# A change to a kernel

A Trainium2 kernel in raw Bass. Each change is traced through the code before it is run; then its result is given, and at the end why.

## The inputs

From the reference program:

~~~python
kernel_name = 'mk_dlrm_tower_d1_rec_r8_e80de9'
~~~

The reference program's inputs, by name, type and shape:

~~~text
dense_ctx: float32 [1024, 16]
ids: int32 [1024, 32]
tbl_0: float32 [125000, 64]
tbl_1: float32 [125000, 64]
tbl_2: float32 [1000, 64]
tbl_3: float32 [1000, 64]
tbl_4: float32 [1250, 64]
tbl_5: float32 [125000, 64]
tbl_6: float32 [12500, 64]
tbl_7: float32 [1250, 64]
tbl_8: float32 [1250, 64]
tbl_9: float32 [1000, 64]
tbl_10: float32 [12500, 64]
tbl_11: float32 [1250, 64]
tbl_12: float32 [1250, 64]
tbl_13: float32 [1000, 64]
tbl_14: float32 [1000, 64]
tbl_15: float32 [1000, 64]
tbl_16: float32 [1250, 64]
tbl_17: float32 [12500, 64]
tbl_18: float32 [1000, 64]
tbl_19: float32 [1250, 64]
tbl_20: float32 [12500, 64]
tbl_21: float32 [1000, 64]
tbl_22: float32 [12500, 64]
tbl_23: float32 [1000, 64]
tbl_24: float32 [1250, 64]
tbl_25: float32 [1000, 64]
tbl_26: float32 [1000, 64]
tbl_27: float32 [12500, 64]
tbl_28: float32 [1000, 64]
tbl_29: float32 [1250, 64]
tbl_30: float32 [1000, 64]
tbl_31: float32 [1000, 64]
W_top1: float32 [544, 512]
b_top1: float32 [512]
W_top2: float32 [512, 256]
b_top2: float32 [256]
W_top3: float32 [256, 1]
L0_rec_kernels: float32 [496, 64, 64]
~~~

## The kernel

This version passes the check below.

~~~python
import concourse.bass as bass
from concourse import mybir
from contextlib import ExitStack
PART = 128
B = 1024
F = 32
D = 64
NF = F // 2
DENSE = 16
H1, H2 = 512, 256
HB = 512
HALVES = B // HB
BT = HB // PART
GROUP = 4
ROWS = 32
PER_Z = GROUP * (ROWS // 2)
DENSE_ROW = 8
def tile_order():
    order = []
    for i in range(F - 2, -1, -1):
        ms = list(range((i + 1) // 2, NF))
        order += [(i, m) for m in (ms if i % 2 else ms[::-1])]
    return order
TILES = tile_order()
UNITS = len(TILES) // 2
for _u in range(UNITS):
    if TILES[2 * _u][1] > TILES[2 * _u + 1][1]:
        TILES[2 * _u], TILES[2 * _u + 1] = TILES[2 * _u + 1], TILES[2 * _u]
Z_TILES = len(TILES) // PER_Z + 1
K_COLS = len(TILES) * PART
K_CHUNK = 1024
K_CHUNKS = K_COLS // K_CHUNK
TILES_A_CHUNK = K_CHUNK // PART
def z_row(t):
    g = t // GROUP
    return t // PER_Z, ROWS * (t % GROUP) + 2 * (g % (ROWS // 2))
def build(nc, ids, tables, kmat, dense_t, w1, b1, w2, b2, w3, out):
    fp32, fp32r, i32 = mybir.dt.float32, mybir.dt.float32r, mybir.dt.int32
    ALU, ACT = mybir.AluOpType, mybir.ActivationFunctionType
    T_SLOTS = 3
    P_SLOTS = 4
    X_SLOTS = 8
    XA_SLOTS = 2
    PAIR_ROWS = 2 * D
    N1, N2 = H1 // PART, H2 // PART
    z_dram = nc.dram_tensor("z_scratch", (Z_TILES, PART, B), fp32, kind="Internal").ap()
    with ExitStack() as ctx:
        def sb(name, shape, dt=fp32):
            return ctx.enter_context(nc.sbuf_tensor(name, shape, dt))
        def sem(name):
            return ctx.enter_context(nc.semaphore(name))
        k_split = sb("k_split", [PART, K_COLS], fp32r)
        x2 = sb("x2", [PART, NF, HB])
        prod = sb("prod", [PART, P_SLOTS, 2 * HB])
        x_high = sb("x_high", [PART, XA_SLOTS, HB], fp32r)
        x_low = sb("x_low", [PART, XA_SLOTS, HB], fp32r)
        x_nat = sb("x_nat", [PART, X_SLOTS, BT, PAIR_ROWS])
        x_dup = sb("x_dup", [PART, BT, 2, D])
        z_out = sb("z_out", [PART, HB])
        ids_all = sb("ids_all", [PART, HALVES * BT * F], i32)
        ids_now = sb("ids_now", [PART, BT * F], i32)
        ident = sb("ident", [PART, PART])
        SEL0 = ROWS - 2
        select = sb("select", [PART, SEL0 + ROWS])
        b1_sb = sb("b1_sb", [PART, N1])
        b2_sb = sb("b2_sb", [PART, N2])
        w3_sb = sb("w3_sb", [PART, N2])
        t_ps = ctx.enter_context(nc.psum_tensor("t_ps", [PART, T_SLOTS, 2 * HB], fp32))
        z_ps = ctx.enter_context(nc.psum_tensor("z_ps", [PART, HB], fp32))
        xt_ps = ctx.enter_context(nc.psum_tensor("xt_ps", [PART, HB], fp32))
        w_flat = x_nat[:, :, :, :].rearrange("p s b c -> p (s b c)")
        w1_sb = w_flat[:, 0:Z_TILES * H1].rearrange("p (k n) -> p k n", n=H1)
        w2_sb = w_flat[:, Z_TILES * H1:Z_TILES * H1 + N1 * H2].rearrange("p (k n) -> p k n", n=H2)
        x2_flat = x2[:, :, :].rearrange("p m b -> p (m b)")
        z_sb = x2_flat[:, 0:Z_TILES * B].rearrange("p (k b) -> p k b", b=B)
        p_flat = prod[:, :, :].rearrange("p s b -> p (s b)")
        x2_left = x2_flat[:, Z_TILES * B:]
        h1_sb = [f[:, 0:N1 * HB].rearrange("p (n b) -> p n b", b=HB) for f in (p_flat, x2_left)]
        y_sb = p_flat[0:1, (N1 + N2) * HB:(N1 + N2) * HB + B]
        h2_sb = [f[:, N1 * HB:(N1 + N2) * HB].rearrange("p (n b) -> p n b", b=HB) for f in (p_flat, x2_left)]
        s_small = sem("small_loaded")
        s_kraw = [sem(f"k_raw_loaded{n}") for n in range(P_SLOTS)]
        s_khigh = sem("k_high_ready")
        s_klow = sem("k_low_ready")
        s_const = sem("constants_ready")
        s_ids = sem("ids_now_ready")
        s_pairs = sem("pool_went_on")
        s_gather = [[sem(f"gathered{n}_{r}") for r in range(2)] for n in range(X_SLOTS)]
        s_dup = sem("x_dup_ready")
        s_xt = sem("x_transposed")
        s_x2 = sem("x2_ready")
        s_xlow = sem("x_low_ready")
        s_main = sem("t_ready")
        s_prod = sem("prod_ready")
        s_sum = sem("sums_done")
        s_xsum = sem("x_sums_done")
        s_zout = sem("z_out_ready")
        s_zstore = sem("z_stored")
        s_zfree = sem("z_out_free")
        s_weights = sem("weights_loaded")
        s_zload = sem("z_loaded")
        s_layer = sem("layer_outputs_in_psum")
        s_act = sem("layer_outputs_in_sbuf")
        s_out = sem("out_stored")
        DUP_CREDIT = 2 * X_SLOTS
        XT_CREDIT = 1
        PROD_CREDIT = T_SLOTS
        SUM_CREDIT = P_SLOTS // 2
        XSUM_CREDIT = 1
        ZOUT_CREDIT = 2
        ZFREE_CREDIT = 1
        SUMS = len(TILES) // GROUP
        SUMS_A_Z = PER_Z // GROUP
        SPLITS = F - 1
        LAST_Z = Z_TILES - 1
        units_until = {i: max(n for n, (j, _) in enumerate(TILES) if j == i) // 2 + 1 for i in range(F - 1)}
        first_unit = {i: min(n for n, (j, _) in enumerate(TILES) if j == i) // 2 for i in range(F - 1)}
        plan = []
        prepped, summed = F, 0
        for u in range(UNITS):
            i_now = min(TILES[2 * u][0], TILES[2 * u + 1][0])
            own = [n for n, (i, _) in enumerate(TILES) if i == i_now]
            while prepped > i_now:
                prepped -= 1
                plan.append(("feature", prepped))
            plan.append(("unit", u))
            if i_now > 0 and prepped == i_now and 2 * u + 1 >= own[len(own) // 2]:
                prepped -= 1
                plan.append(("feature", prepped))
            if u % 2 == 0 and u >= 2:
                plan.append(("sum", summed))
                summed += 1
            if u == UNITS - 5:
                plan.append(("embedding sums", 0))
        while summed < SUMS:
            plan.append(("sum", summed))
            summed += 1
        z_order = []
        for what, n in plan:
            if what == "sum" and n % SUMS_A_Z == SUMS_A_Z - 1:
                z_order.append(n // SUMS_A_Z)
            elif what == "embedding sums":
                z_order.append(LAST_Z)
        LAYERS = [(1, hb, n) for hb in range(HALVES) for n in range(N1)]
        LAYERS += [(2, hb, n) for hb in range(HALVES) for n in range(N2)]
        LAYERS += [(3, hb, 0) for hb in range(HALVES)]
        BANKS = 2 * T_SLOTS
        def bank(q):
            return t_ps[:, q % BANKS // 2, q % 2 * HB:q % 2 * HB + HB]
        block = ctx.enter_context(nc.Block())
        @block.sync
        def _(sp):
            sp.dma_start(ids_all[:, :], ids).then_inc(s_small, 16)
            for slot in range(P_SLOTS):
                for half in range(2):
                    sp.dma_start(prod[D * half:D * half + D, slot, :], kmat[slot]).then_inc(s_kraw[slot], 16)
            sp.dma_start(b1_sb[:, :], b1).then_inc(s_small, 16)
            sp.dma_start(b2_sb[:, :], b2).then_inc(s_small, 16)
            sp.dma_start(w3_sb[:, :], w3).then_inc(s_small, 16)
            with sp.Fori(1, K_CHUNKS // P_SLOTS) as r:
                for slot in range(P_SLOTS):
                    sp.wait_ge(s_klow, r * P_SLOTS + (slot + 1 - P_SLOTS))
                    src = kmat[bass.ds(r * P_SLOTS + slot, 1)].rearrange("c p n -> (c p) n")
                    for half in range(2):
                        sp.dma_start(prod[D * half:D * half + D, slot, :], src).then_inc(s_kraw[slot], 16)
            with sp.Fori(0, HALVES) as h:
                for n, zt in enumerate(z_order):
                    sp.wait_ge(s_zout, h * Z_TILES + (n + 1 + ZOUT_CREDIT))
                    sp.dma_start(z_dram[zt][:, bass.ds(h * HB, HB)], z_out[:, :]).then_inc(s_zstore, 16)
                    sp.wait_ge(s_zstore, h * (16 * Z_TILES) + 16 * (n + 1))
                    sp.sem_inc(s_zfree, 1)
            sp.wait_ge(s_dup, HALVES * F + DUP_CREDIT)
            sp.dma_start(w1_sb, w1).then_inc(s_weights, 16)
            sp.dma_start(w2_sb, w2).then_inc(s_weights, 16)
            sp.wait_ge(s_prod, HALVES * UNITS + PROD_CREDIT)
            sp.wait_ge(s_xsum, HALVES + XSUM_CREDIT)
            for zt in range(LAST_Z):
                sp.dma_start(z_sb[:, zt, :], z_dram[zt]).then_inc(s_zload, 16)
            lo, hi = DENSE_ROW, DENSE_ROW + DENSE
            sp.dma_start(z_sb[0:lo, LAST_Z, :], z_dram[LAST_Z][0:lo, :]).then_inc(s_zload, 16)
            sp.dma_start(z_sb[lo:hi, LAST_Z, :], dense_t).then_inc(s_zload, 16)
            sp.dma_start(z_sb[hi:PART, LAST_Z, :], z_dram[LAST_Z][hi:PART, :]).then_inc(s_zload, 16)
            sp.wait_ge(s_act, len(LAYERS))
            sp.dma_start(out, y_sb[:, :]).then_inc(s_out, 16)
            sp.wait_ge(s_out, 16)
        @block.gpsimd
        def _(pool):
            nc.gpsimd.memset(ident[:, :], 0.0).then_inc(s_const, 1)
            nc.gpsimd.memset(select[:, :], 0.0).then_inc(s_const, 1)
            pool.wait_ge(s_small, 64)
            nc.gpsimd.tensor_copy(ids_now[:, :], ids_all[:, 0:BT * F]).then_inc(s_ids, 1)
            pool.wait_ge(s_const, 2)
            nc.gpsimd.affine_select(out=ident[:, :], in_=ident[:, :], compare_op=ALU.not_equal, fill=1.0,
                                    base=0, pattern=[[-1, PART]], channel_multiplier=1).then_inc(s_const, 1)
            pool.wait_ge(s_const, 3)
            nc.gpsimd.memset(select[0:D, SEL0:SEL0 + 1], 1.0).then_inc(s_const, 1)
            pool.wait_ge(s_const, 4)
            nc.gpsimd.memset(select[D:PART, SEL0 + 1:SEL0 + 2], 1.0).then_inc(s_const, 1)
            pool.sem_inc(s_dup, DUP_CREDIT)
            pool.sem_inc(s_xt, XT_CREDIT)
            pool.sem_inc(s_prod, PROD_CREDIT)
            pool.sem_inc(s_sum, SUM_CREDIT)
            pool.sem_inc(s_xsum, XSUM_CREDIT)
            pool.sem_inc(s_zout, ZOUT_CREDIT)
            pool.sem_inc(s_zfree, ZFREE_CREDIT)
            with pool.Fori(0, HALVES) as h:
                pool.wait_ge(s_ids, h + 1)
                pool.sem_inc(s_pairs, 1)
                for n in range(NF):
                    m, slot = NF - 1 - n, n % X_SLOTS
                    pool.wait_ge(s_dup, h * F + 2 * (n + 1))
                    pool.sem_inc(s_pairs, 1)
                    for r in (1, 0):
                        f = 2 * m + r
                        for bt in range(BT):
                            nc.gpsimd.indirect_dma_start(
                                x_nat[:, slot, bt, D * r:D * r + D], None, tables[f],
                                bass.IndirectOffsetOnAxis(ap=ids_now[:, bt * F + f:bt * F + f + 1], axis=0),
                            ).then_inc(s_gather[slot][r], 16)
                for slot in range(X_SLOTS):
                    for r in range(2):
                        pool.wait_ge(s_gather[slot][r], (h + 1) * (16 * BT * NF // X_SLOTS))
                        pool.sem_inc(s_pairs, 1)
                nc.gpsimd.tensor_copy(ids_now[:, :], ids_all[:, bass.ds((HALVES - 1 - h) * (BT * F), BT * F)])\
                    .then_inc(s_ids, 1)
        @block.scalar
        def _(act):
            with act.Fori(0, K_CHUNKS // P_SLOTS) as r:
                for slot in range(P_SLOTS):
                    act.wait_ge(s_kraw[slot], (r + 1) * 32)
                    nc.scalar.activation(k_split[:, bass.ds((r * P_SLOTS + slot) * K_CHUNK, K_CHUNK)],
                                         prod[:, slot, :], ACT.Copy).then_inc(s_khigh, 1)
            with act.Fori(0, HALVES) as h:
                def feature(i):
                    m, slot = i // 2, (NF - 1 - i // 2) % X_SLOTS
                    act.wait_ge(s_gather[slot][i % 2],
                                h * (16 * BT * NF // X_SLOTS) + 16 * BT * ((NF - 1 - m) // X_SLOTS + 1))
                    act.wait_ge(s_xt, h * F + (F - 1 - i + XT_CREDIT))
                    rows = x_nat[:, slot, :, D * (i % 2):D * (i % 2) + D]
                    nc.scalar.activation(x_dup[:, :, :, :], rows.unsqueeze(2).broadcast_to([PART, BT, 2, D]),
                                         ACT.Copy).then_inc(s_dup, 1)
                    if i < F - 1:
                        if i + 2 < F - 1:
                            act.wait_ge(s_main, h * UNITS + units_until[i + 2])
                        act.wait_ge(s_xt, h * F + (F - i + XT_CREDIT))
                        nc.scalar.activation(x_high[:, i % XA_SLOTS, :], xt_ps[:, :], ACT.Copy)
                    else:
                        act.wait_ge(s_prod, h * UNITS + PROD_CREDIT)
                        act.wait_ge(s_xsum, h + XSUM_CREDIT)
                        act.wait_ge(s_xt, h * F + (F - i + XT_CREDIT))
                    rows = slice(D * (i % 2), D * (i % 2) + D)
                    nc.scalar.activation(x2[rows, i // 2, :], xt_ps[rows, :], ACT.Copy).then_inc(s_x2, 1)
                def z_tile(n, src):
                    act.wait_ge(s_zfree, h * Z_TILES + (n + ZFREE_CREDIT))
                    nc.scalar.activation(z_out[:, :], src[:, :], ACT.Copy).then_inc(s_zout, 1)
                n = 0
                for what, k in plan:
                    if what == "feature":
                        feature(k)
                    elif what == "sum" and k % SUMS_A_Z == SUMS_A_Z - 1:
                        act.wait_ge(s_sum, h * SUMS + (k + 1 + SUM_CREDIT))
                        z_tile(n, z_ps)
                        n += 1
                    elif what == "embedding sums":
                        act.wait_ge(s_xsum, h + (1 + XSUM_CREDIT))
                        z_tile(n, xt_ps)
                        n += 1
            act.wait_ge(s_small, 64)
            for q, (layer, hb, n) in enumerate(LAYERS):
                act.wait_ge(s_layer, q + 1)
                if layer == 1:
                    nc.scalar.activation(h1_sb[hb][:, n, :], bank(q), ACT.Relu, bias=b1_sb[:, n:n + 1]).then_inc(s_act, 1)
                elif layer == 2:
                    nc.scalar.activation(h2_sb[hb][:, n, :], bank(q), ACT.Relu, bias=b2_sb[:, n:n + 1]).then_inc(s_act, 1)
                else:
                    nc.scalar.activation(y_sb[0:1, hb * HB:hb * HB + HB], bank(q)[0:1, :], ACT.Copy).then_inc(s_act, 1)
        @block.vector
        def _(dve):
            with dve.Fori(0, K_CHUNKS // P_SLOTS) as r:
                for slot in range(P_SLOTS):
                    dve.wait_ge(s_khigh, r * P_SLOTS + (slot + 1))
                    low = k_split[D:PART, bass.ds((r * P_SLOTS + slot) * K_CHUNK, K_CHUNK)]
                    nc.vector.tensor_tensor(low, prod[D:PART, slot, :], low.bitcast(fp32), ALU.subtract).then_inc(s_klow, 1)
            with dve.Fori(0, HALVES) as h:
                waiting = []
                def low_part():
                    i = waiting.pop(0)
                    dve.wait_ge(s_x2, h * F + (F - i))
                    nc.vector.tensor_tensor(x_low[:, i % XA_SLOTS, :], xt_ps[:, :],
                                            x_high[:, i % XA_SLOTS, :].bitcast(fp32), ALU.subtract).then_inc(s_xlow, 1)
                for what, k in plan:
                    if what == "feature" and k < F - 1:
                        if waiting:
                            low_part()
                        waiting.append(k)
                    if what != "unit":
                        continue
                    (ia, ma), (ib, mb) = TILES[2 * k], TILES[2 * k + 1]
                    if waiting and waiting[0] >= min(ia, ib):
                        low_part()
                    dve.wait_ge(s_main, h * UNITS + (k + 1))
                    if k == first_unit[min(ia, ib)]:
                        dve.wait_ge(s_x2, h * F + (F - min(ia, ib)))
                    if k % 2 == 0:
                        dve.wait_ge(s_sum, h * SUMS + (k // 2 + 1))
                    if ma == mb:
                        xj = x2[:, ma:ma + 1, :].broadcast_to([PART, 2, HB])
                    else:
                        xj = x2[:, ma:mb + 1, :]
                    view = lambda t: t.rearrange("p (t b) -> p t b", b=HB)
                    nc.vector.tensor_tensor(view(prod[:, k % P_SLOTS, :]), view(t_ps[:, k % T_SLOTS, :]), xj,
                                            ALU.mult).then_inc(s_prod, 1)
                    if waiting:
                        low_part()
        @block.tensor
        def _(pe):
            pe.wait_ge(s_const, 5)
            with pe.Fori(0, HALVES) as h:
                def feature(i):
                    pe.wait_ge(s_dup, h * F + (F - i + DUP_CREDIT))
                    if i == F - 1:
                        pe.wait_ge(s_zout, h * Z_TILES + 1)
                    else:
                        pe.wait_ge(s_x2, h * F + (F - 1 - i))
                        if i < F - 2:
                            pe.wait_ge(s_xlow, h * SPLITS + (F - 2 - i))
                    for bt in range(BT):
                        last = nc.tensor.transpose(xt_ps[:, bt * PART:bt * PART + PART],
                                                   x_dup[:, bt, :, :].rearrange("p r d -> p (r d)"), ident[:, :])
                    last.then_inc(s_xt, 1)
                def unit(u):
                    pe.wait_ge(s_prod, h * UNITS + max(u + 1, PROD_CREDIT))
                    for t in (2 * u, 2 * u + 1):
                        i, m = TILES[t]
                        if u == first_unit[i]:
                            pe.wait_ge(s_xlow, h * SPLITS + (F - 1 - i))
                        if t % TILES_A_CHUNK == 0:
                            pe.wait_ge(s_klow, t // TILES_A_CHUNK + 1)
                        dst = t_ps[:, u % T_SLOTS, t % 2 * HB:t % 2 * HB + HB]
                        weights = k_split[:, t * PART:t * PART + PART]
                        nc.tensor.matmul(dst, weights, x_high[:, i % XA_SLOTS, :], start=True, stop=False)
                        last = nc.tensor.matmul(dst, weights, x_low[:, i % XA_SLOTS, :], start=False, stop=True)
                    last.then_inc(s_main, 1)
                def selector(k):
                    return select[:, SEL0 - 2 * k:SEL0 - 2 * k + ROWS]
                def sum_round(g):
                    pe.wait_ge(s_prod, h * UNITS + (2 * g + 2 + PROD_CREDIT))
                    k = g % SUMS_A_Z
                    if g == 0:
                        pe.wait_ge(s_zout, h * Z_TILES + ZOUT_CREDIT)
                    elif k == 0:
                        pe.wait_ge(s_zout, h * Z_TILES + (z_order.index(g // SUMS_A_Z - 1) + 1 + ZOUT_CREDIT))
                    for c in range(GROUP):
                        u = 2 * g + c // 2
                        last = nc.tensor.matmul(z_ps[ROWS * c:ROWS * c + ROWS, :], selector(k),
                                                prod[:, u % P_SLOTS, c % 2 * HB:c % 2 * HB + HB],
                                                start=(k == 0), stop=(k == SUMS_A_Z - 1))
                    last.then_inc(s_sum, 1)
                def embedding_sums():
                    pe.wait_ge(s_x2, h * F + F)
                    pe.wait_ge(s_xlow, h * SPLITS + SPLITS)
                    for m in range(NF):
                        k, c = m // GROUP, m % GROUP
                        last = nc.tensor.matmul(xt_ps[ROWS * c:ROWS * c + ROWS, :], selector(k), x2[:, m, :],
                                                start=(k == 0), stop=(k == NF // GROUP - 1))
                    last.then_inc(s_xsum, 1)
                steps = {"feature": feature, "unit": unit, "sum": sum_round, "embedding sums": lambda _: embedding_sums()}
                for what, k in plan:
                    steps[what](k)
            pe.wait_ge(s_weights, 32)
            pe.wait_ge(s_zload, 16 * (Z_TILES + 2))
            pe.wait_ge(s_prod, HALVES * UNITS + PROD_CREDIT)
            need = {2: N1, 3: N2}
            for q, (layer, hb, n) in enumerate(LAYERS):
                ready = q - BANKS + 1
                if layer > 1:
                    ready = max(ready, 1 + max(p for p, (la, b, _) in enumerate(LAYERS) if (la, b) == (layer - 1, hb)))
                if ready > 0:
                    pe.wait_ge(s_act, ready)
                lots, rows = {1: (Z_TILES, PART), 2: (N1, PART), 3: (N2, 1)}[layer]
                for k in range(lots):
                    if layer == 1:
                        w, x = w1_sb[:, k, n * PART:n * PART + PART], z_sb[:, k, hb * HB:hb * HB + HB]
                    elif layer == 2:
                        w, x = w2_sb[:, k, n * PART:n * PART + PART], h1_sb[hb][:, k, :]
                    else:
                        w, x = w3_sb[:, k:k + 1], h2_sb[hb][:, k, :]
                    last = nc.tensor.matmul(bank(q)[0:rows, :], w, x, start=(k == 0), stop=(k == lots - 1))
                last.then_inc(s_layer, 1)
def kernel(**inputs):
    import numpy as np
    import concourse.bacc as bacc
    from concourse.bass_utils import run_bass_kernel_spmd
    given = {k: np.asarray(v) for k, v in inputs.items()}
    pair = {}
    for i in range(F):
        for j in range(i + 1, F):
            pair[i, j] = len(pair)
    kernels = given["L0_rec_kernels"]
    kmat = np.zeros((len(TILES), D, 2, D), kernels.dtype)
    w_top1 = given["W_top1"]
    w1 = np.zeros((Z_TILES, PART, H1), w_top1.dtype)
    for t, (i, m) in enumerate(TILES):
        zt, row = z_row(t)
        for r in range(2):
            if 2 * m + r > i:
                p = pair[i, 2 * m + r]
                kmat[t, :, r] = kernels[p]
                w1[zt, row + r] = w_top1[F + p]
    for f in range(F):
        m = f // 2
        w1[-1, ROWS * (m % GROUP) + 2 * (m // GROUP) + f % 2] = w_top1[f]
    w1[-1, DENSE_ROW:DENSE_ROW + DENSE] = w_top1[F + len(pair):]
    kmat = kmat.reshape(K_CHUNKS, TILES_A_CHUNK, D, PART).transpose(0, 2, 1, 3).reshape(K_CHUNKS, D, K_CHUNK)
    arrays = {
        "ids": given["ids"].reshape(HALVES * BT, PART, F).transpose(1, 0, 2).reshape(PART, -1),
        "kmat": kmat,
        "dense_t": given["dense_ctx"].T,
        "w1": w1.transpose(1, 0, 2),
        "b1": given["b_top1"].reshape(-1, PART).T,
        "w2": given["W_top2"].reshape(-1, PART, H2).transpose(1, 0, 2),
        "b2": given["b_top2"].reshape(-1, PART).T,
        "w3": given["W_top3"].reshape(-1, PART).T,
        **{f"tbl_{f}": given[f"tbl_{f}"] for f in range(F)},
    }
    arrays = {f"in_{k}": np.ascontiguousarray(v) for k, v in arrays.items()}
    nc = bacc.Bacc("TRN2", target_bir_lowering=False, num_devices=1)
    aps = {k[3:]: nc.dram_tensor(k, a.shape, mybir.dt.from_np(a.dtype), kind="ExternalInput").ap()
           for k, a in arrays.items()}
    out = nc.dram_tensor("out_y", (1, B), mybir.dt.float32, kind="ExternalOutput").ap()
    tables = [aps.pop(f"tbl_{f}") for f in range(F)]
    build(nc, tables=tables, out=out, **aps)
    result = run_bass_kernel_spmd(nc, [arrays], core_ids=[0])
    return result.results[0]["out_y"].reshape(B, 1)
~~~

## The check

Each version is built for the chip and then run in the instruction-level simulator with its race detector on. The run must end, and the outputs must be finite and agree with the reference within bounds. A version can fail by a data race, a semaphore race, a deadlock, NaN or inf, wrong values, a read of memory that it has not written, or a refusal by the build. The simulator fills memory that was never written with NaN and refuses most reads of bytes that still belong to an earlier tile.

## Change 1, to the kernel above

~~~diff
--- before.py
+++ after.py
@@ -70,14 +70,20 @@
         xt_ps = ctx.enter_context(nc.psum_tensor("xt_ps", [PART, HB], fp32))
         w_flat = x_nat[:, :, :, :].rearrange("p s b c -> p (s b c)")
         w1_sb = w_flat[:, 0:Z_TILES * H1].rearrange("p (k n) -> p k n", n=H1)
-        w2_sb = w_flat[:, Z_TILES * H1:Z_TILES * H1 + N1 * H2].rearrange("p (k n) -> p k n", n=H2)
-        x2_flat = x2[:, :, :].rearrange("p m b -> p (m b)")
-        z_sb = x2_flat[:, 0:Z_TILES * B].rearrange("p (k b) -> p k b", b=B)
-        p_flat = prod[:, :, :].rearrange("p s b -> p (s b)")
-        x2_left = x2_flat[:, Z_TILES * B:]
-        h1_sb = [f[:, 0:N1 * HB].rearrange("p (n b) -> p n b", b=HB) for f in (p_flat, x2_left)]
-        y_sb = p_flat[0:1, (N1 + N2) * HB:(N1 + N2) * HB + B]
-        h2_sb = [f[:, N1 * HB:(N1 + N2) * HB].rearrange("p (n b) -> p n b", b=HB) for f in (p_flat, x2_left)]
+        w2_sb = w_flat[:, Z_TILES * H1:Z_TILES * H1 + N1 * H2]
+        h1_sb = prod[:, :, :].rearrange("p s (t b) -> p (s t) b", b=HB)
+        h2_sb = x2[:, 0:HALVES * N2, :]
+        y_sb = x2[0:1, HALVES * N2:HALVES * N2 + HALVES, :]
+        def parts(at, n):
+            return k_split[:, at:at + n], k_split[:, at + n:at + 2 * n]
+        at_z = 2 * Z_TILES * H1
+        at_w2 = at_z + 2 * HALVES * Z_TILES * HB
+        at_h1 = at_w2 + 2 * N1 * H2
+        w1_parts = [parts(2 * k * H1, H1) for k in range(Z_TILES)]
+        z_parts = [[parts(at_z + 2 * (hb * Z_TILES + k) * HB, HB) for k in range(Z_TILES)] for hb in range(HALVES)]
+        w2_parts = parts(at_w2, N1 * H2)
+        h1_parts = [parts(at_h1 + 2 * q * HB, HB) for q in range(HALVES * N1)]
+        MLP_COLS = at_h1 + 2 * HALVES * N1 * HB
         s_small = sem("small_loaded")
         s_kraw = [sem(f"k_raw_loaded{n}") for n in range(P_SLOTS)]
         s_khigh = sem("k_high_ready")
@@ -98,7 +104,11 @@
         s_zstore = sem("z_stored")
         s_zfree = sem("z_out_free")
         s_weights = sem("weights_loaded")
-        s_zload = sem("z_loaded")
+        s_zload = [sem(f"z_loaded{hb}") for hb in range(HALVES)]
+        s_high = sem("mlp_operands_high")
+        s_low = sem("mlp_operands_low")
+        s_h1high = sem("h1_high")
+        s_h1low = sem("h1_low")
         s_layer = sem("layer_outputs_in_psum")
         s_act = sem("layer_outputs_in_sbuf")
         s_out = sem("out_stored")
@@ -127,7 +137,7 @@
             if i_now > 0 and prepped == i_now and 2 * u + 1 >= own[len(own) // 2]:
                 prepped -= 1
                 plan.append(("feature", prepped))
-            if u % 2 == 0 and u >= 2:
+            if u % 2 == 1 and u >= 3:
                 plan.append(("sum", summed))
                 summed += 1
             if u == UNITS - 5:
@@ -141,12 +151,28 @@
                 z_order.append(n // SUMS_A_Z)
             elif what == "embedding sums":
                 z_order.append(LAST_Z)
+        Z_KEPT = z_order[-1]
+        z_loads = [(0, zt) for zt in z_order] + [(1, zt) for zt in z_order[:-1]]
+        z_slot = {key: NF - 1 - n for n, key in enumerate(z_loads)}
+        def x2_free(m):
+            return max(u for u in range(UNITS) if m in (TILES[2 * u][1], TILES[2 * u + 1][1])) + 1
+        def z_raw(hb, zt):
+            return x2[:, z_slot[hb, zt], :] if (hb, zt) in z_slot else z_out[:, :]
+        SPLIT = [x for zt in z_order for x in (("w1", 0, zt), ("z", 0, zt))]
+        SPLIT += [("w2", 0, 0)] + [("z", 1, zt) for zt in z_order]
+        def split_operands(kind, hb, k):
+            if kind == "w1":
+                return w1_sb[:, k, :], w1_parts[k]
+            if kind == "w2":
+                return w2_sb, w2_parts
+            return z_raw(hb, k), z_parts[hb][k]
         LAYERS = [(1, hb, n) for hb in range(HALVES) for n in range(N1)]
         LAYERS += [(2, hb, n) for hb in range(HALVES) for n in range(N2)]
         LAYERS += [(3, hb, 0) for hb in range(HALVES)]
-        BANKS = 2 * T_SLOTS
+        BANKS = 2 * T_SLOTS + 2
         def bank(q):
-            return t_ps[:, q % BANKS // 2, q % 2 * HB:q % 2 * HB + HB]
+            q = q % BANKS
+            return t_ps[:, q // 2, q % 2 * HB:q % 2 * HB + HB] if q < 2 * T_SLOTS else (z_ps, xt_ps)[q % 2][:, :]
         block = ctx.enter_context(nc.Block())
         @block.sync
         def _(sp):
@@ -169,19 +195,8 @@
                     sp.dma_start(z_dram[zt][:, bass.ds(h * HB, HB)], z_out[:, :]).then_inc(s_zstore, 16)
                     sp.wait_ge(s_zstore, h * (16 * Z_TILES) + 16 * (n + 1))
                     sp.sem_inc(s_zfree, 1)
-            sp.wait_ge(s_dup, HALVES * F + DUP_CREDIT)
-            sp.dma_start(w1_sb, w1).then_inc(s_weights, 16)
-            sp.dma_start(w2_sb, w2).then_inc(s_weights, 16)
-            sp.wait_ge(s_prod, HALVES * UNITS + PROD_CREDIT)
-            sp.wait_ge(s_xsum, HALVES + XSUM_CREDIT)
-            for zt in range(LAST_Z):
-                sp.dma_start(z_sb[:, zt, :], z_dram[zt]).then_inc(s_zload, 16)
-            lo, hi = DENSE_ROW, DENSE_ROW + DENSE
-            sp.dma_start(z_sb[0:lo, LAST_Z, :], z_dram[LAST_Z][0:lo, :]).then_inc(s_zload, 16)
-            sp.dma_start(z_sb[lo:hi, LAST_Z, :], dense_t).then_inc(s_zload, 16)
-            sp.dma_start(z_sb[hi:PART, LAST_Z, :], z_dram[LAST_Z][hi:PART, :]).then_inc(s_zload, 16)
             sp.wait_ge(s_act, len(LAYERS))
-            sp.dma_start(out, y_sb[:, :]).then_inc(s_out, 16)
+            sp.dma_start(out, y_sb).then_inc(s_out, 16)
             sp.wait_ge(s_out, 16)
         @block.gpsimd
         def _(pool):
@@ -223,13 +238,29 @@
                         pool.sem_inc(s_pairs, 1)
                 nc.gpsimd.tensor_copy(ids_now[:, :], ids_all[:, bass.ds((HALVES - 1 - h) * (BT * F), BT * F)])\
                     .then_inc(s_ids, 1)
+            pool.wait_ge(s_dup, HALVES * F + DUP_CREDIT)
+            pool.dma_start(w1_sb, w1).then_inc(s_weights, 16)
+            pool.dma_start(w2_sb, w2).then_inc(s_weights, 16)
+            pool.wait_ge(s_xsum, HALVES + XSUM_CREDIT)
+            for hb, zt in z_loads:
+                m = z_slot[hb, zt]
+                pool.wait_ge(s_prod, (HALVES - 1) * UNITS + x2_free(m) + PROD_CREDIT)
+                pool.wait_ge(s_zstore, 16 * (hb * Z_TILES + z_order.index(zt) + 1))
+                src = z_dram[zt][:, hb * HB:hb * HB + HB]
+                if zt < LAST_Z:
+                    pool.dma_start(x2[:, m, :], src).then_inc(s_zload[hb], 16)
+                else:
+                    lo, hi = DENSE_ROW, DENSE_ROW + DENSE
+                    pool.dma_start(x2[0:lo, m, :], src[0:lo, :]).then_inc(s_zload[hb], 16)
+                    pool.dma_start(x2[lo:hi, m, :], dense_t[:, hb * HB:hb * HB + HB]).then_inc(s_zload[hb], 16)
+                    pool.dma_start(x2[hi:PART, m, :], src[hi:PART, :]).then_inc(s_zload[hb], 16)
         @block.scalar
         def _(act):
             with act.Fori(0, K_CHUNKS // P_SLOTS) as r:
                 for slot in range(P_SLOTS):
                     act.wait_ge(s_kraw[slot], (r + 1) * 32)
-                    nc.scalar.activation(k_split[:, bass.ds((r * P_SLOTS + slot) * K_CHUNK, K_CHUNK)],
-                                         prod[:, slot, :], ACT.Copy).then_inc(s_khigh, 1)
+                    nc.scalar.copy(k_split[:, bass.ds((r * P_SLOTS + slot) * K_CHUNK, K_CHUNK)],
+                                   prod[:, slot, :]).then_inc(s_khigh, 1)
             with act.Fori(0, HALVES) as h:
                 def feature(i):
                     m, slot = i // 2, (NF - 1 - i // 2) % X_SLOTS
@@ -237,22 +268,21 @@
                                 h * (16 * BT * NF // X_SLOTS) + 16 * BT * ((NF - 1 - m) // X_SLOTS + 1))
                     act.wait_ge(s_xt, h * F + (F - 1 - i + XT_CREDIT))
                     rows = x_nat[:, slot, :, D * (i % 2):D * (i % 2) + D]
-                    nc.scalar.activation(x_dup[:, :, :, :], rows.unsqueeze(2).broadcast_to([PART, BT, 2, D]),
-                                         ACT.Copy).then_inc(s_dup, 1)
+                    nc.scalar.copy(x_dup[:, :, :, :], rows.unsqueeze(2).broadcast_to([PART, BT, 2, D])).then_inc(s_dup, 1)
                     if i < F - 1:
                         if i + 2 < F - 1:
                             act.wait_ge(s_main, h * UNITS + units_until[i + 2])
                         act.wait_ge(s_xt, h * F + (F - i + XT_CREDIT))
-                        nc.scalar.activation(x_high[:, i % XA_SLOTS, :], xt_ps[:, :], ACT.Copy)
+                        nc.scalar.copy(x_high[:, i % XA_SLOTS, :], xt_ps[:, :])
                     else:
                         act.wait_ge(s_prod, h * UNITS + PROD_CREDIT)
                         act.wait_ge(s_xsum, h + XSUM_CREDIT)
                         act.wait_ge(s_xt, h * F + (F - i + XT_CREDIT))
                     rows = slice(D * (i % 2), D * (i % 2) + D)
-                    nc.scalar.activation(x2[rows, i // 2, :], xt_ps[rows, :], ACT.Copy).then_inc(s_x2, 1)
+                    nc.scalar.copy(x2[rows, i // 2, :], xt_ps[rows, :]).then_inc(s_x2, 1)
                 def z_tile(n, src):
                     act.wait_ge(s_zfree, h * Z_TILES + (n + ZFREE_CREDIT))
-                    nc.scalar.activation(z_out[:, :], src[:, :], ACT.Copy).then_inc(s_zout, 1)
+                    nc.scalar.copy(z_out[:, :], src[:, :]).then_inc(s_zout, 1)
                 n = 0
                 for what, k in plan:
                     if what == "feature":
@@ -265,15 +295,28 @@
                         act.wait_ge(s_xsum, h + (1 + XSUM_CREDIT))
                         z_tile(n, xt_ps)
                         n += 1
+            act.wait_ge(s_weights, 32)
+            act.wait_ge(s_main, HALVES * UNITS)
+            for kind, hb, k in SPLIT:
+                if kind == "z" and k == z_order[0]:
+                    act.wait_ge(s_zload[hb], 16 * (sum(b == hb for b, _ in z_loads) + 2))
+                raw, (high, _) = split_operands(kind, hb, k)
+                if kind == "z" and (hb, k) not in z_slot:
+                    act.wait_ge(s_zout, HALVES * Z_TILES + ZOUT_CREDIT)
+                nc.scalar.copy(high, raw).then_inc(s_high, 1)
             act.wait_ge(s_small, 64)
+            act.wait_ge(s_prod, HALVES * UNITS + PROD_CREDIT)
+            act.wait_ge(s_sum, HALVES * SUMS + SUM_CREDIT)
             for q, (layer, hb, n) in enumerate(LAYERS):
                 act.wait_ge(s_layer, q + 1)
                 if layer == 1:
-                    nc.scalar.activation(h1_sb[hb][:, n, :], bank(q), ACT.Relu, bias=b1_sb[:, n:n + 1]).then_inc(s_act, 1)
+                    nc.scalar.activation(h1_sb[:, q, :], bank(q), ACT.Relu, bias=b1_sb[:, n:n + 1]).then_inc(s_act, 1)
+                    act.wait_ge(s_act, q + 1)
+                    nc.scalar.copy(h1_parts[q][0], h1_sb[:, q, :]).then_inc(s_h1high, 1)
                 elif layer == 2:
-                    nc.scalar.activation(h2_sb[hb][:, n, :], bank(q), ACT.Relu, bias=b2_sb[:, n:n + 1]).then_inc(s_act, 1)
+                    nc.scalar.activation(h2_sb[:, hb * N2 + n, :], bank(q), ACT.Relu, bias=b2_sb[:, n:n + 1]).then_inc(s_act, 1)
                 else:
-                    nc.scalar.activation(y_sb[0:1, hb * HB:hb * HB + HB], bank(q)[0:1, :], ACT.Copy).then_inc(s_act, 1)
+                    nc.scalar.copy(y_sb[0:1, hb, :], bank(q)[0:1, :]).then_inc(s_act, 1)
         @block.vector
         def _(dve):
             with dve.Fori(0, K_CHUNKS // P_SLOTS) as r:
@@ -312,6 +355,14 @@
                                             ALU.mult).then_inc(s_prod, 1)
                     if waiting:
                         low_part()
+            for n, item in enumerate(SPLIT):
+                raw, (high, low) = split_operands(*item)
+                dve.wait_ge(s_high, n + 1)
+                nc.vector.tensor_tensor(low, raw, high.bitcast(fp32), ALU.subtract).then_inc(s_low, 1)
+            for q in range(HALVES * N1):
+                high, low = h1_parts[q]
+                dve.wait_ge(s_h1high, q + 1)
+                nc.vector.tensor_tensor(low, h1_sb[:, q, :], high.bitcast(fp32), ALU.subtract).then_inc(s_h1low, 1)
         @block.tensor
         def _(pe):
             pe.wait_ge(s_const, 5)
@@ -367,25 +418,36 @@
                 steps = {"feature": feature, "unit": unit, "sum": sum_round, "embedding sums": lambda _: embedding_sums()}
                 for what, k in plan:
                     steps[what](k)
-            pe.wait_ge(s_weights, 32)
-            pe.wait_ge(s_zload, 16 * (Z_TILES + 2))
+            def product(dst, w, x, cols, first, last_one):
+                (wh, wl), (xh, xl) = w, x
+                nc.tensor.matmul(dst, wh[:, cols], xh, start=first, stop=False)
+                nc.tensor.matmul(dst, wl[:, cols], xh, start=False, stop=False)
+                return nc.tensor.matmul(dst, wh[:, cols], xl, start=False, stop=last_one)
             pe.wait_ge(s_prod, HALVES * UNITS + PROD_CREDIT)
-            need = {2: N1, 3: N2}
-            for q, (layer, hb, n) in enumerate(LAYERS):
-                ready = q - BANKS + 1
-                if layer > 1:
-                    ready = max(ready, 1 + max(p for p, (la, b, _) in enumerate(LAYERS) if (la, b) == (layer - 1, hb)))
-                if ready > 0:
-                    pe.wait_ge(s_act, ready)
-                lots, rows = {1: (Z_TILES, PART), 2: (N1, PART), 3: (N2, 1)}[layer]
-                for k in range(lots):
-                    if layer == 1:
-                        w, x = w1_sb[:, k, n * PART:n * PART + PART], z_sb[:, k, hb * HB:hb * HB + HB]
-                    elif layer == 2:
-                        w, x = w2_sb[:, k, n * PART:n * PART + PART], h1_sb[hb][:, k, :]
-                    else:
-                        w, x = w3_sb[:, k:k + 1], h2_sb[hb][:, k, :]
-                    last = nc.tensor.matmul(bank(q)[0:rows, :], w, x, start=(k == 0), stop=(k == lots - 1))
+            pe.wait_ge(s_zout, HALVES * Z_TILES + ZOUT_CREDIT)
+            for hb in range(HALVES):
+                for k in z_order:
+                    pe.wait_ge(s_low, SPLIT.index(("z", hb, k)) + 1)
+                    for n in range(N1):
+                        last = product(bank(hb * N1 + n), w1_parts[k], z_parts[hb][k],
+                                       slice(n * PART, n * PART + PART), k == z_order[0], k == z_order[-1])
+                        if k == z_order[-1]:
+                            last.then_inc(s_layer, 1)
+            for hb in range(HALVES):
+                for n in range(N2):
+                    q = LAYERS.index((2, hb, n))
+                    pe.wait_ge(s_act, q - BANKS + 1)
+                    for k in range(N1):
+                        pe.wait_ge(s_h1low, hb * N1 + k + 1)
+                        last = product(bank(q), w2_parts, h1_parts[hb * N1 + k],
+                                       slice(k * H2 + n * PART, k * H2 + n * PART + PART), k == 0, k == N1 - 1)
+                    last.then_inc(s_layer, 1)
+            for hb in range(HALVES):
+                q = LAYERS.index((3, hb, 0))
+                pe.wait_ge(s_act, LAYERS.index((2, hb, N2 - 1)) + 1)
+                for k in range(N2):
+                    last = nc.tensor.matmul(bank(q)[0:1, :], w3_sb[:, k:k + 1], h2_sb[:, hb * N2 + k, :],
+                                            start=(k == 0), stop=(k == N2 - 1))
                 last.then_inc(s_layer, 1)
 def kernel(**inputs):
     import numpy as np
~~~

### Trace

1. Hunks in order.
 - Views: `w2_sb` becomes 2-D. `h1_sb` lies over `prod`, `h2_sb` and `y_sb` over `x2`, and the split operands over `k_split`.
 - Semaphores: `s_zload` becomes a list; `s_high`, `s_low`, `s_h1high` and `s_h1low` are new.
 - Plan: a sum follows odd units from 3 instead of even units from 2.
 - Tables: `z_loads`, `z_slot`, `x2_free`, `SPLIT`; `BANKS` is 8, adding `z_ps` and `xt_ps`.
 - SP loses the weight and z loads; Pool gains them, per half, into `x2` slots.
 - ACT: `copy` replaces `activation(..., ACT.Copy)`; splitting and h1 high parts are added.
 - DVE: low parts are added. PE: layers 1 and 2 use three products each.

2. Constants. `TILES` has 16 + 2·(15+...+1) = 256 entries, so `UNITS` = 128, `Z_TILES` = 5, `SUMS` = 64 and `K_COLS` = 32768. Sum g now follows unit 2g+3: sum 0 after unit 3, sum 15 after 33, sum 47 after 97, sum 62 after 127, and sum 63 in the tail. The embedding sums follow unit 123. Hence `z_order` = [0, 1, 2, 4, 3].

3. Does the later sum deadlock DVE or PE? DVE unit k (even) waits `s_sum` for k//2+1, which with credit 2 means k/2-1 sums done. For k=4 that is sum 0, which PE issues after unit 3. PE sum 0 needs `2 * g + 2` products, units 0 and 1. PE unit 4 needs `s_prod` 5, so two products. Middle: DVE unit 64 needs sum 30, issued after unit 63 and needing units 60 and 61. Last: DVE unit 126 needs sum 61, issued after unit 125. Slot k%4 was last read by sum k/2-2, already counted. No cycle.

4. Does ACT stay in step? `z_tile` 0 waits for sum 15, placed after unit 33 and after any feature of that turn. All engines walk the same plan, and PE features wait only on earlier ACT features. Sum 16 comes at unit 35 and waits `s_zout` for z 0, which ACT copies in between. At unit 123 DVE has already made the low part of feature 0, since the trailing `if waiting: low_part()` makes it after unit 117's product. Closed.

5. Space in `k_split`: `at_z` = 5120, `at_w2` = 15360, `at_h1` = 17408, `MLP_COLS` = 25600, below 32768. The regions are disjoint. Who still reads the kernels? PE units; ACT writes only after `act.wait_ge(s_main, HALVES * UNITS)`, and DVE writes each low part after the matching `s_high`. Closed.

6. Weights over `x_nat`: 2560 + 1024 = 3584 columns out of 4096. Pool waits `s_dup` for 64+16, so all 64 duplicates have been read; the gathers were waited for on Pool itself. ACT waits `s_weights` 32, the whole total of two DMAs.

7. Are the DMA shapes legal? `w2` is [128, 4, 256] and `w2_sb` is [128, 1024]; `out` is [1, 1024] and `y_sb` is [1, 2, 512]. The element counts agree (131072 and 1024), and so does the element order, because the SBUF ranges are contiguous. Whether the builder demands equal dimensions is not shown, and the Trainium skill does not say. This stays an open risk and not a finding.

8. z loads. `z_slot`: (0,0)→15, (0,1)→14, (0,2)→13, (0,4)→12, (0,3)→11, (1,0)→10, (1,1)→9, (1,2)→8, (1,4)→7. Could DVE still read the slot? The last feature's units are (14,15) at 120 through (0,1) at 127. For m=15 the wait covers 121 products of the second half, for m=11 123, for m=7 125. PE's `embedding_sums` also reads every m, and `s_xsum >= HALVES + XSUM_CREDIT` covers that. The ACT writes of `x2` precede those sums through `s_x2`. Closed.

9. Is `s_zstore` safe at intermediate values? For (1,4) the wait is 16·(5+3+1) = 144. SP waits for every store before it issues the next, so only one store's increments are in flight and 144 means nine whole stores. The Trainium skill's DMA page warns that in-flight DMAs sharing a semaphore can fill each other's counts; that is excluded here. For `s_zload`, half 0 totals 16·7 and half 1 totals 16·6, and ACT waits exactly `sum(b == hb) + 2` = 7 and 6. The dense rows 8 to 23 complete slots 12 and 7. Closed.

10. (1,3) has no slot and comes from `z_out`. Its last write is the tenth ACT copy; ACT waits `s_zout` 12 before reading, and DVE follows through `s_high`. Nothing writes `z_out` again, and the SP store only reads it. Closed.

11. SPLIT has 16 items: indices 0 to 9 alternate w1 and z of half 0, 10 is w2, 11 to 15 are z of half 1. PE waits `s_low` for `SPLIT.index(("z", hb, k)) + 1`, 2 first and 16 last. w1 of k precedes its z, and w2 precedes layer 2. Each low part follows its high part. Raw and high shapes match at 512, or 1024 for w2. The outputs are fp32r written by ACT and DVE, SBUF operands both may write. The three products omit only low times low, which is small.

12. PSUM. Banks 0 to 5 are free after `s_prod` reaches 259. Bank 6 is `z_ps`, bank 7 is `xt_ps`; PE waits `s_zout` 12, past the last ACT reads of both. The last DVE read of `xt_ps` is covered by `s_xlow` inside `embedding_sums`. Does interleaving n inside k break accumulation? The PSUM page says the clearing covers the bank holding the output; each n has its own bank, with `start` only on the first product. Increments come only at `z_order[-1]`, in q order 0..3, then 4..7. Closed.

13. Layer 2 has q = 8..11 on banks 0..3, waiting `s_act` 1..4, hence the earlier Relu reads of those banks. The weight slice k·256 + n·128 matches w2's layout. Layer 3 has q = 12, 13 on banks 4, 5; it waits `s_act` 10 and 12, covering the h2 writes and the reads of those banks.

14. h1 over `prod`: ACT waits all of `s_prod` and `s_sum` 130, so neither DVE nor PE uses `prod`. The high copy waits `s_act` q+1, so ACT's own Relu has landed. DVE waits `s_h1high`, PE `s_h1low`. h2 in `x2` 0..3 and y in 4..5 avoid raw z slots 7..15, and their old readers are done. ACT never waits for a layer that needs its later work: q=8 needs only h1 work ACT issued before it.

15. SP now waits only `s_act` 14 for the output; 8+4+2 increments exist. The removed `s_xsum` and `s_prod` waits moved to Pool with the loads.

16. No fault is found. The riskiest new access is the DMA into `x2` during the final units, closed by `x2_free(m)` with the `s_xsum` wait. The DMA shapes of step 7 remain the one unresolved point. The forecast is a pass.

Verdict before the run: it passes the check (chance of passing: 80 in 100).

### Result

The version passed the check.

## Why change 1 passed

A near version failed with a data race:

~~~text
RaceCondition: Single-core race (core 0)
READ(z_out) without proper synchronization with prior op WRITE(z_out) which is Activation instruction #232, but this READ is only synchronized with Activation instructions through #231.
Prior Instruction I-1199 : ACT TensorCopy wait:S[z_out_free]>=R[Activation_tmp_1196] out=[dt.float32@z_out_set:[[512, 128], [1, 512]]] in=[dt.float32@z_ps_set:[[512, 128], [1, 512]]]  update:S[z_out_ready]++1
Current Instruction I-1221 : ACT TensorCopy out=[dt.float32r@k_split_set+13312:[[32768, 128], [1, 512]]] in=[dt.float32@z_out_set:[[512, 128], [1, 512]]]  update:S[mlp_operands_high]++1
~~~

From that version to this one:

~~~diff
--- before.py
+++ after.py
@@ -302,5 +302,5 @@
                     act.wait_ge(s_zload[hb], 16 * (sum(b == hb for b, _ in z_loads) + 2))
                 raw, (high, _) = split_operands(kind, hb, k)
-                if raw is z_out:
+                if kind == "z" and (hb, k) not in z_slot:
                     act.wait_ge(s_zout, HALVES * Z_TILES + ZOUT_CREDIT)
                 nc.scalar.copy(high, raw).then_inc(s_high, 1)
~~~

The place most easily broken is the one z tile with no `x2` slot. `z_loads` leaves out the last tile of half 1, so `z_raw(1, 3)` returns `z_out[:, :]`. ACT writes that buffer in `z_tile` and reads it back in the split. Both are on ACT, but the checker does not take queue order as ordering the read after the write.

The near version guarded its wait with `if raw is z_out:`. Since `z_raw` returns a new view, that identity test is false and the `s_zout` wait is not emitted.

The message matches: I-1199 copies `z_ps` to `z_out` and increments `z_out_ready`. I-1221 reads `z_out` into `k_split` at 13312, which is 5120 + 2·(5+3)·512, the high part of half 1, tile 3. It is synchronised only through Activation #231, one short of #232.

This version tests `(hb, k) not in z_slot` and emits `act.wait_ge(s_zout, HALVES * Z_TILES + ZOUT_CREDIT)`, 12: two credits plus ten copies. DVE follows through `s_high`.

The deciding rule, that a read must be synchronised with the earlier write even on one engine, comes from the message. The Trainium skill's VectorE page reports stale same-engine reads on trn2 in a few measured cases, one with a ScalarE accumulator output. This exact pair was not run on a chip.

The trace in hindsight. The forecast was right. Step 10 decided it: it finds the one tile that stays in `z_out` and the wait of 12 before its read. Step 16 ranks the DMA into `x2` as riskiest, while the near version broke at the `z_out` read.

Step 4 is false where it says "PE features wait only on earlier ACT features". PE also waits for the same feature's duplicate, `F - i + DUP_CREDIT`, for DVE through `s_xlow`, and for `s_zout` at the first feature. As to the duplicate, the conclusion holds, since ACT issues it before its wait for the transpose.

The result settles step 7's open point: the build accepts the `w2` and `out` DMAs with differing dimensions. The other numbers recount correctly.

To carry over. When a wait in a kernel generator is emitted under a Python condition, evaluate that condition for the exact item that needs it; an `is` test against a buffer fails once a helper returns a fresh view. Check too that a same-engine read of a just-written buffer has before it a wait that covers the last write, or an explicit drain.
